# A change to a kernel

A Trainium2 kernel in raw Bass. Each change is traced through the code before it is run; then its result is given, and at the end why.

## The inputs

The reference program's inputs, by name, type and shape:

~~~text
x: float32 [1250, 1024]
src: int32 [20000]
dst: int32 [20000]
L0_gnn_rms_w: float32 [1024]
L0_gnn_W_down: float32 [1024, 256]
L0_gnn_Wl: float32 [256, 256]
L0_gnn_Wr: float32 [256, 256]
L0_gnn_att: float32 [4, 64]
L0_gnn_W_up: float32 [256, 1024]
L0_ffn_w_gate: float32 [352, 1024]
L0_ffn_w_up: float32 [352, 1024]
L0_ffn_w_down: float32 [1024, 352]
~~~

## The kernel

This version passes the check below. Parts that the changes do not touch are left out, as marked.

~~~python
from contextlib import ExitStack
import concourse.bass as bass
from concourse import mybir
N, IN, HID, H, D = 1250, 1024, 256, 4, 64
E, INTER, FP4 = 20000, 352, 16
P = 128
NB = 10
BN = N // NB
TILES = -(-E // P)
STEPS = TILES + NB - 1
PAIRS = STEPS // 2
PADDED = STEPS + 4
FOURS = -(-STEPS // 4)
KC = IN // P
CH = 2 * BN
# ... lines 16 to 21 stand in the diff
EXT = 2 * H + 1
BIG = 1e30
FAR = 5000.0
RING = 4
UP_BANKS = ((3, 4), (1, 2))
DOWN_BANKS = (0, 3)
SPLIT = 112
QCOLS = (P, P, INTER - 2 * P)
MAGIC = 1.5 * 2.0 ** 22
class Chain:
    def __init__(self, engine, semaphore):
        self.engine, self.semaphore, self.base, self.k = engine, semaphore, 0, 0
    def link(self, instruction):
        instruction.then_inc(self.semaphore, 1)
        self.k += 1
        self.engine.wait_ge(self.semaphore, self.base + self.k)
    def enter(self, index, each):
        self.before, self.each = self.base + self.k, each
        self.base, self.k = self.before + index * each, 0
# ... lines 41 to 43 left out
def gnn_ffn(nc, x, xT, src, dst, rms, w_down, w_lr, att, w_up, f_gu, f_down, out, xl_table, gu_table, dn_table):
    fp32, bf16, i32 = mybir.dt.float32, mybir.dt.bfloat16, mybir.dt.int32
    ALU, ACT, AX = mybir.AluOpType, mybir.ActivationFunctionType, mybir.AxisListType
    ctx = ExitStack()
    with ctx:
        def sb(name, shape, dt=fp32):
# ... lines 50 to 57 stand in the diff
            def take(self, *shape, parts=P):
                size = 1
                for n in shape:
# ... lines 61 to 67 stand in the diff
                return view.rearrange(f"p ({' '.join(names)}) -> p {' '.join(names)}",
                                      **{c: n for c, n in zip(names[1:], shape[1:])})
        c0 = Cursor()
        xT_sb = c0.take(KC, N)
        x_rows = c0.take(NB, IN, parts=BN)
        wd_sb = c0.take(KC, HID)
        wlr_sb = c0.take(2, W2)
# ... lines 75 to 98 stand in the diff
        f_y = c1.take(IN, parts=BN)
        f_v = c1.take(IN, parts=BN)
# ... lines 101 to 112 left out
        xr_all = sb("xr_all", [P, NB * PARTS * HID // 2])
        xr_parts = xr_all[0:BN, :].bitcast(bf16).rearrange("p (b a f) -> p b a f", b=NB, a=PARTS)
# ... lines 115 to 127 stand in the diff
        att_row = sb("att_row", [P, HID])
        rms_sb = sb("rms_sb", [P, KC])
        idx = sb("idx", [P, STEPS], i32)
        rel = sb("rel", [P, PADDED])
# ... lines 132 to 138 stand in the diff
        act_msg = sb("act_msg", [P, 2, W2])
        q_max = sb("q_max", [P, NQ])
# ... lines 141 to 146 left out
        r_y = sb("r_y", [BN, NB])
        r_t = sb("r_t", [BN, NB])
        r_half = sb("r_half", [BN, NB])
        neg_mean = sb("neg_mean", [BN, NB])
        shift = neg_mean
        extras = xr_all[:, 0:STEPS * EXT].rearrange("p (s e) -> p s e", e=EXT)
        seg_last = sb("seg_last", [PAIRS, 256])
        node_ext = sb("node_ext", [BN, NB, EXT])
# ... lines 155 to 160 stand in the diff
        thresholds = ty[:, 0:16]
        below = ty[:, 16:32]
        last_block = ty[:, 32:34]
        tile_end = ty[:, 34:36]
# ... lines 165 to 178 stand in the diff
        m_bwd = xp[:, 1024:2048].rearrange("p (h e) -> p h e", h=H)
        m_e = xp[:, 2048:3072].rearrange("p (h e) -> p h e", h=H)
# ... lines 181 to 189 left out
        edges_in, params_in, xT_in, x_in, lr_in, att_in = (
            sem(n) for n in ("edges_in", "params_in", "xT_in", "x_in", "lr_in", "att_in"))
        edges_blank, iotas_done, ones_done, idents_done = (
            sem(n) for n in ("edges_blank", "iotas_done", "ones_done", "idents_done"))
        dve_own = sem("dve_own")
        passed_ready, tile_no_ready, chosen_ready, step_edges_ready, tables_ready = (
# ... lines 196 to 213 stand in the diff
        shifted, exp_in, exp_done, weighted_ready, step_summed = (
            sem(n) for n in ("shifted", "exp_in", "exp_done", "weighted_ready", "step_summed"))
        zeros_done = sem("zeros_done")
        wu_in, weights_back, x_back = sem("wu_in"), sem("weights_back"), sem("x_back")
# ... lines 218 to 222 left out
        gu_ready, gate_read, gu_used, h_rounding_in, h_exact, hq_ready, hq_turned, hq_copied = (
            sem(n) for n in ("gu_ready", "gate_read", "gu_used", "h_rounding_in", "h_exact", "hq_ready", "hq_turned",
                             "hq_copied"))
        down_ready, out_ready, out_stored = sem("down_ready"), sem("out_ready"), sem("out_stored")
# ... lines 227 to 235 stand in the diff
                n = gu_rows(t)
                sp.dma_start(gu_t[:, :, t * P:t * P + n], q_turned[:, :, 0:n]).then_inc(wq_stored, 16)
            else:
                at = (t - FP4_TILES) * 2 * P
                sp.dma_start(dn_table[0:2 * P, at:at + 2 * P].rearrange("(c p) n -> p c n", p=P),
                             q_turned[:, 0:4, :].rearrange("p (c j) n -> p c (j n)", c=2)).then_inc(wq_stored, 16)
                sp.dma_start(dn_table[2 * P:INTER, at:at + 2 * P],
                             q_turned[0:QCOLS[2], 4:6, :].rearrange("p j n -> p (j n)")).then_inc(wq_stored, 16)
        @block.sync
        def _(sp):
            sp.wait_ge(edges_blank, 1)
            for t, edges in enumerate((src, dst)):
                full = E // P - P
                sp.dma_start(edge_i[:, t, 0, :], edges[0:P * P].rearrange("(p e) -> p e", p=P)).then_inc(edges_in, 16)
                sp.dma_start(edge_i[0:full, t, 1, :],
                             edges[P * P:(P + full) * P].rearrange("(p e) -> p e", p=full)).then_inc(edges_in, 16)
                sp.dma_start(edge_i[full:full + 1, t, 1, 0:E % P],
# ... lines 253 to 283 stand in the diff
            sp.dma_start(x1[SPLIT:BN], xv[SPLIT:BN]).then_inc(x_back, 16)
            sp.dma_start(wu_sb, w_up.rearrange("(c p) f -> p c f", p=P)).then_inc(wu_in, 16)
            sp.wait_ge(wq_stored, 16 * WQ_STORES)
            sp.dma_start(gu_sb, gu_table.rearrange("(c p) n -> p c n", p=P)).then_inc(weights_back, 16)
            sp.dma_start(dn_sb[:, 0:2, :], dn_table[0:2 * P].rearrange("(c p) n -> p c n", p=P)).then_inc(weights_back, 16)
# ... lines 289 to 296 left out
        def _(pool):
            nc.gpsimd.iota(count_i[:, :], pattern=[[1, STEPS]], base=0, channel_multiplier=0).then_inc(iotas_done, 1)
            nc.gpsimd.iota(part_i[:, :], pattern=[[P, 2]], base=0, channel_multiplier=1).then_inc(iotas_done, 1)
            nc.gpsimd.iota(slide_i[:, :], pattern=[[1, P + 3]], base=-1, channel_multiplier=-1).then_inc(iotas_done, 1)
            pool.wait_ge(var_ready, 2)
            nc.gpsimd.tensor_tensor(r_y[:, :], r_a[:, :], r_half[:, :], ALU.pow).then_inc(power_ready, 1)
# ... lines 303 to 310 stand in the diff
                    out=gathered[:, s, :], out_offset=None, in_=xl_table[:, :],
                    in_offset=bass.IndirectOffsetOnAxis(ap=idx[:, s:s + 1], axis=0),
# ... lines 313 to 316 left out
        def _(act):
            def exact_below(v, w, t):
                act.wait_ge(q_exact_in, t)
                nc.scalar.activation(w, v, ACT.Copy, scale=1.0 - 2.0 ** -24).then_inc(q_exact, 1)
            def turned_out(t):
                for half in range(2):
                    act.wait_ge(wq_turned, 2 * t + half + 1)
                    if t and half == 0:
                        act.wait_ge(wq_stored, 16 * (t if t <= FP4_TILES else FP4_TILES + 2 * (t - FP4_TILES)))
                    if t < FP4_TILES:
                        n = gu_rows(t)
                        nc.scalar.activation(
                            q_turned[:, 4 * half:4 * half + 4, 0:n],
                            bank[6 + half][:, :].rearrange("p (c n) -> p c n", c=4)[:, :, 0:n], ACT.Copy).then_inc(wq_copied, 1)
                    elif half == 0:
                        nc.scalar.activation(q_turned[:, 0:4, :], bank[6][:, :].rearrange("p (c n) -> p c n", c=4),
                                             ACT.Copy).then_inc(wq_copied, 1)
                    else:
                        nc.scalar.activation(q_turned[0:QCOLS[2], 4:6, :],
                                             bank[7][0:QCOLS[2], 0:2 * P].rearrange("p (c n) -> p c n", c=2),
                                             ACT.Copy).then_inc(wq_copied, 1)
            act.wait_ge(c_ready, 1)
# ... lines 339 to 361 stand in the diff
                                     ACT.Copy).then_inc(onehotT_copied, 1)
            def leaky(g, slot):
                act.wait_ge(msg_added, g + 1)
                nc.scalar.activation(act_msg[:, slot, :], msg[:, slot, :], ACT.Relu, scale=0.8).then_inc(act_ready, 1)
# ... lines 366 to 384 left out
            for n in range(3):
                act.wait_ge(pairs_ready, n + 1)
                if n < 2:
                    nc.scalar.activation(m_e[:, 2 * n:2 * n + 2, :], bank[n][0:PAIRS, :].rearrange("p (h e) -> p h e", h=2),
                                         ACT.Copy).then_inc(pairs_copied, 1)
                else:
# ... lines 391 to 397 stand in the diff
                    act.wait_ge(up_ready, 2 * b - 2)
                nc.scalar.activation(attendedT[:, slot, :, :],
                                     bank[(0, 7)[slot]][:, 0:2 * BN].rearrange("p (c n) -> p c n", c=2),
                                     ACT.Copy).then_inc(attended_copied, 1)
# ... lines 402 to 460 left out
        def _(dve):
# ... lines 462 to 514 left out
            def quantise(y, v, w, m, q, n, width, rounding, exact, count):
                blocks = width // FP4
                def b3(a):
                    return a.rearrange("p (g e) -> p g e", e=FP4)
                def per_block(a):
                    return a[0:n, 0:blocks].unsqueeze(2).broadcast_to([n, blocks, FP4])
                link(nc.vector.tensor_reduce(q_max[0:n, 0:blocks], b3(y), AX.X, ALU.max, apply_absolute_value=True))
                link(nc.vector.tensor_scalar(q_scale[0:n, 0:blocks], q_max[0:n, 0:blocks], 1.0 / 6.0, 1e-12, ALU.mult, ALU.max))
                link(nc.vector.reciprocal(q_max[0:n, 0:blocks], q_scale[0:n, 0:blocks]))
                nc.vector.tensor_tensor(b3(v), b3(y), per_block(q_max), ALU.mult).then_inc(rounding, 1)
                dve.wait_ge(rounding, count)
                link(nc.vector.tensor_scalar(m.bitcast(i32), v.bitcast(i32), 0x7F800000, None, ALU.bitwise_and))
                link(nc.vector.tensor_scalar(m, m, 1.0, MAGIC, ALU.max, ALU.mult))
                dve.wait_ge(exact, count)
                link(nc.vector.tensor_scalar(w.bitcast(i32), w.bitcast(i32), 1, None, ALU.bitwise_or))
                link(nc.vector.tensor_tensor(w, w, m, ALU.add))
# ... lines 531 to 544 stand in the diff
                    link(nc.vector.bn_stats(stats[:, half, :], x_rows[:, b, half * 512:half * 512 + 512]))
                link(nc.vector.bn_aggr(mean_var[:, b, :], stats[:, :, :].rearrange("p a b -> p (a b)")))
            nc.vector.tensor_scalar(r_a[:, :], mean_var[:, :, 1], 1.0 + 1e-6, 1e-11, ALU.mult, ALU.add).then_inc(var_ready, 1)
            nc.vector.tensor_scalar(neg_mean[:, :], mean_var[:, :, 0], -1.0, None, ALU.mult).then_inc(var_ready, 1)
# ... lines 549 to 551 left out
            link(nc.vector.tensor_scalar(r_t[:, :], r_t[:, :], -0.5, 1.5, ALU.mult, ALU.add))
            link(nc.vector.tensor_tensor(r_y[:, :], r_y[:, :], r_t[:, :], ALU.mult))
# ... lines 554 to 583 stand in the diff
                                                   rel[:, bass.ds(2 * g + u, 1)], None, ALU.is_equal)
                done.then_inc(onehot_ready, 1)
            def add_source(g, slot, turn):
# ... lines 587 to 604 stand in the diff
                dve.wait_ge(dve_weighed, g + 1)
                nc.vector.tensor_reduce(score[:, bass.ds(2 * g, 2), :],
                                        act_msg[:, slot, :].rearrange("p (u h d) -> p u h d", u=2, h=H),
                                        AX.X, ALU.add).then_inc(att_done, 1)
# ... lines 609 to 625 left out
            dve.wait_ge(act_ready, PAIRS - 2)
            add_source(PAIRS - 1, 0, 16 * ((PAIRS + 1) // 2))
# ... lines 628 to 635 stand in the diff
            nc.vector.tensor_copy(carry[:, 1:2], seg_pair[:, 255:256]).then_inc(ends_ready, 1)
# ... lines 637 to 679 left out
            dve.wait_ge(max_turned, 1)
# ... lines 681 to 691 stand in the diff
            def weigh_source(g, slot):
# ... lines 693 to 713 stand in the diff
            link(nc.vector.tensor_copy(node_ext[:, :, :], sums))
            own_p = self_rest
            link(nc.vector.tensor_tensor(own_p[:, :, :], node_ext[:, :, H:2 * H],
                                         node_ext[:, :, 2 * H:EXT].broadcast_to([BN, NB, H]), ALU.subtract))
            link(nc.vector.tensor_scalar(own_p[:, :, :], own_p[:, :, :], 1.0, None, ALU.add))
# ... lines 719 to 727 stand in the diff
                                               bank[n][0:BN, :].rearrange("p (b f) -> p b f", b=2), ALU.add)
# ... lines 729 to 804 left out
        def _(pe):
# ... lines 806 to 812 left out
            for t in range(2):
                at = bank[7][:, (t + 1) * STEPS:(t + 2) * STEPS]
                mm(at, edge_f[:, t, 0, :], chosen[:, 0, :], start=True, stop=False)
                last = mm(at, edge_f[0:TILES - P, t, 1, :], chosen[0:TILES - P, 1, :], start=False, stop=True)
            last.then_inc(step_edges_ready, 1)
            pe.wait_ge(wd_ready, 1)
            for half in range(2):
                for k in range(KC):
                    last = mm(bank[4][:, half:half + 1], wd_sb[:, k, half * P:half * P + P], ones[:, 0:1],
                              start=(k == 0), stop=(k == KC - 1))
            last.then_inc(c_ready, 1)
            pe.wait_ge(c_copied, 1)
            pe.wait_ge(lr_in, 16)
# ... lines 826 to 851 stand in the diff
                    for k in range(KC):
                        last = mm(bank[half][:, 0:CH], wd_sb[:, k, half * P:half * P + P],
                                  xT_sb[:, k, bass.ds(c * CH, CH)], start=(k == 0), stop=(k == KC - 1))
# ... lines 855 to 865 stand in the diff
                    last = nc.tensor.transpose(bank[slot][0:BN, u * P // 2:(u + 1) * P // 2].bitcast(bf16),
                                               onehot[:, slot, u, :], ident_bf[:, :])
                last.then_inc(onehotT_ready, 1)
            def target_rows(g, slot, blocks):
                pe.wait_ge(onehotT_copied, g + 1)
                for u in range(2):
                    for a in range(PARTS):
# ... lines 873 to 881 stand in the diff
                return [nc.s_assert_within((word >> (4 * j)) & 15, min_val=0, max_val=NB - 1,
                                           skip_runtime_bounds_check_because="a digit is the number of a block")
                        for j in range(digits_read)]
# ... lines 885 to 887 left out
            blocks = blocks_of(0)
# ... lines 889 to 892 left out
            with pe.Fori(0, (PAIRS - 3) // 2) as i:
                blocks = blocks_of(i + 1)
                for u in range(2):
                    g, slot = 2 * i + 2 + u, u
# ... lines 897 to 908 stand in the diff
                    for u in range(2):
                        last = nc.tensor.transpose(bank[n][0:PAIRS, h * 256 + u * P:h * 256 + u * P + P],
                                                   pairs[:, u, 2 * n + h, :], ident)
                last.then_inc(pairs_ready, 1)
            for u in range(2):
                last = nc.tensor.transpose(bank[2][0:PAIRS, u * P:u * P + P],
# ... lines 915 to 934 left out
            for u in range(2):
                last = nc.tensor.transpose(bank[2][:, u * PAIRS:(u + 1) * PAIRS], seg_last[:, u * P:(u + 1) * P], small)
            last.then_inc(max_turned, 1)
            pe.wait_ge(zeros_done, 1)
            for n in range(6):
                mm(bank[n][:, :], zeros[0:1, 0:P], zeros[0:1, :], start=True, stop=True)
            def sum_step(g, slot, blocks):
# ... lines 942 to 957 stand in the diff
                    last = nc.tensor.transpose(bank[(0, 7)[slot]][:, c * BN:(c + 1) * BN],
                                               attended[:, slot, c * P:(c + 1) * P],
                                               ident[0:BN, 0:BN])
                last.then_inc(attended_turned, 1)
            def project_up(b, slot):
# ... lines 963 to 965 left out
                for half in range(2):
                    for c in range(2):
                        last = mm(bank[UP_BANKS[slot][half]][0:BN, :], attendedT[:, slot, c, :],
# ... lines 969 to 1034 left out
def kernel(x, src, dst, L0_gnn_rms_w, L0_gnn_W_down, L0_gnn_Wl, L0_gnn_Wr, L0_gnn_att, L0_gnn_W_up,
# ... lines 1036 to 1054 left out
    nc = bacc.Bacc("TRN2", target_bir_lowering=False, num_devices=1)
    args = [nc.dram_tensor(name, a.shape, mybir.dt.from_np(a.dtype), kind="ExternalInput").ap()
# ... lines 1057 to 1063 stand in the diff
    result = run_bass_kernel_spmd(nc, [arrays], core_ids=[0])
    return result.results[0]["out"]
~~~

## The check

Each version is built for the chip and then run in the instruction-level simulator with its race detector on. The run must end, and the outputs must be finite and agree with the reference within bounds. A version can fail by a data race, a semaphore race, a deadlock, NaN or inf, wrong values, a read of memory that it has not written, or a refusal by the build. The simulator fills memory that was never written with NaN and refuses most reads of bytes that still belong to an earlier tile.

## Change 1, to the kernel above

~~~diff
--- before.py
+++ after.py
@@ -16,6 +16,7 @@
 CHUNKS = N // CH
 PARTS = 3
 W2 = 2 * HID
+ROW = HID + H
 GU = 2 * INTER
 NQ = IN // FP4
 NQH = INTER // FP4
@@ -50,8 +51,8 @@
             return ctx.enter_context(nc.sbuf_tensor(name, shape, dt))
         def sem(name):
             return ctx.enter_context(nc.semaphore(name))
-        arena = sb("arena", [P, STEPS * HID])
-        gathered = arena[:, :].rearrange("p (s f) -> p s f", f=HID)
+        arena = sb("arena", [P, STEPS * ROW])
+        gathered = arena[:, :].rearrange("p (s f) -> p s f", f=ROW)
         class Cursor:
             def __init__(self, at=0):
                 self.at = at
@@ -61,7 +62,7 @@
                     size *= n
                 view = arena[0:parts, self.at:self.at + size]
                 self.at += size
-                assert self.at <= STEPS * HID
+                assert self.at <= STEPS * ROW
                 if len(shape) == 1:
                     return view
                 names = "abcd"[:len(shape)]
@@ -75,24 +76,30 @@
         hT = c0.take(2, CH)
         cT = c0.take(2, BN)
         cW = c0.take(W2, parts=BN)
-        centred = c0.take(2, W2, parts=BN)
+        centred = c0.take(W2, parts=BN)
         xr_sb = c0.take(NB, HID, parts=BN)
         rest = c0.take(2, HID, parts=BN)
         self_sum = c0.take(2, HID, parts=BN)
-        xl_sb = c0.take(NB, HID, parts=BN)
-        q_in = c0.take(IN)
+        weighed_l = c0.take(2, HID, parts=BN)
+        xl_sb = c0.take(NB, ROW, parts=BN)
+        count_i = c0.take(STEPS).bitcast(i32)
+        slide_i = c0.take(P + 3).bitcast(i32)
+        QUANTISER_AT = STEPS * ROW - 6 * IN - KC * P
+        assert c0.at <= QUANTISER_AT
+        c0 = Cursor(QUANTISER_AT)
+        q_in = c0.take(2, IN)
         q_v = c0.take(IN)
         q_w = c0.take(IN)
         q_m = c0.take(IN)
         q_out = c0.take(IN)
         q_turned = c0.take(KC, P)
         c1 = Cursor()
-        xl_back = c1.take(NB, HID, parts=BN)
+        xl_back = c1.take(NB, ROW, parts=BN)
         gu_sb = c1.take(KC, GU)
         dn_sb = c1.take(3, IN)
         wu_sb = c1.take(2, IN)
         x1 = c1.take(NB, IN, parts=BN)
-        BACK_STEPS = -(-c1.at // HID)
+        BACK_STEPS = -(-c1.at // ROW)
         merged = c1.take(NB, HID, parts=BN)
         attended = c1.take(2, HID, parts=BN)
         attendedT = c1.take(2, 2, BN)
@@ -115,13 +122,11 @@
         self_parts = sb("self_parts", [BN, NB, PARTS, H], bf16)
         self_score = sb("self_score", [BN, NB, H])
         self_rest = sb("self_rest", [BN, NB, H])
-        count_i = c0.take(STEPS).bitcast(i32)
         count_row = sb("count_row", [P, STEPS])
         count_bf = sb("count_bf", [P, P], bf16)
         part_i = sb("part_i", [P, 2], i32)
         part_no = sb("part_no", [P, 2])
         ones = sb("ones", [P, P])
-        slide_i = c0.take(P + 3).bitcast(i32)
         slide = sb("slide", [P, P + 3])
         ident = slide[:, 1:P + 1]
         ident_bf = sb("ident_bf", [P, P], bf16)
@@ -132,7 +137,6 @@
         four_blocks = sb("four_blocks", [1, FOURS], i32)
         seg = sb("seg", [P, STEPS])
         score = sb("score", [P, STEPS, H])
-        dst_self = sb("dst_self", [P, STEPS, H])
         onehot = sb("onehot", [P, 2, 2, BN], bf16)
         onehotT = sb("onehotT", [BN, 2, 2, P], bf16)
         msg = sb("msg", [P, 2, W2])
@@ -155,6 +159,7 @@
         psum = ctx.enter_context(nc.psum_tensor("psum", [P, 8, 512], fp32))
         bank = [psum[:, n, :] for n in range(8)]
         sum_at = psum[:, 0:5, :].rearrange("p a b -> p (a b)")
+        self_at = psum[:, 4:6, :].rearrange("p a b -> p (a b)")
         edge_i = msg[:, 0, :].bitcast(i32).rearrange("p (t g e) -> p t g e", t=2, g=2)
         edge_f = msg[:, 1, :].rearrange("p (t g e) -> p t g e", t=2, g=2)
         ty = act_msg[:, :, :].rearrange("p a b -> p (a b)")
@@ -165,14 +170,13 @@
         passed = ty[:, 40:40 + 2 * STEPS].rearrange("p (g s) -> p g s", g=2)
         tile_no = ty[:, 400:400 + STEPS]
         chosen = ty[:, 600:600 + 2 * STEPS].rearrange("p (g s) -> p g s", g=2)
-        weighted = msg
-        wide_onehot = ty[:, 0:4 * BN].rearrange("p (s u n) -> p s u n", s=2, u=2)
-        zeros = ty[:, 500:1012]
+        wide_onehot = ty[:, 0:8 * BN].rearrange("p (s u n) -> p s u n", s=4, u=2)
+        zeros = msg[:, 0, :]
         digits = ty[0:1, 600:600 + 4 * FOURS]
         digit = digits.rearrange("p (n j) -> p j n", j=4)
         four = ty[0:1, 800:800 + FOURS]
-        inside = dst_self[:, :, 0]
-        inside2 = dst_self[:, :, 1]
+        inside = ty[:, 40:40 + STEPS]
+        inside2 = ty[:, 40 + STEPS:40 + 2 * STEPS]
         xp = xr_all[0:PAIRS, :]
         assert NB * PARTS * HID // 2 >= 3 * H * 256
         m_fwd = xp[:, 0:1024].rearrange("p (h e) -> p h e", h=H)
@@ -196,18 +200,18 @@
             sem(n) for n in ("passed_ready", "tile_no_ready", "chosen_ready", "step_edges_ready", "tables_ready"))
         wd_ready, c_ready, c_copied, cw_ready, cw_copied = (
             sem(n) for n in ("wd_ready", "c_ready", "c_copied", "cw_ready", "cw_copied"))
-        var_ready, power_ready, h_ready, h_copied, lr_ready, centred_ready, lr_scaled, split_done = (
+        var_ready, power_ready, h_ready, h_copied, lr_ready, centred_ready, split_done = (
             sem(n) for n in ("var_ready", "power_ready", "h_ready", "h_copied", "lr_ready", "centred_ready",
-                             "lr_scaled", "split_done"))
+                             "split_done"))
         xl_stored, xl_in = sem("xl_stored"), sem("xl_in")
         wq_in, wq_ready, wq_turned, wq_copied, wq_stored = (
             sem(n) for n in ("wq_in", "wq_ready", "wq_turned", "wq_copied", "wq_stored"))
         q_exact_in, q_exact = sem("q_exact_in"), sem("q_exact")
         gathered_in = [sem(f"gathered_in{r}") for r in range(RING)]
-        dve_weighed, leaked = sem("dve_weighed"), sem("leaked")
-        onehot_ready, onehotT_ready, onehotT_copied, xr_ready, msg_added, selfs_read, act_ready, att_done = (
+        dve_weighed = sem("dve_weighed")
+        onehot_ready, onehotT_ready, onehotT_copied, xr_ready, msg_added, act_ready, att_done = (
             sem(n) for n in ("onehot_ready", "onehotT_ready", "onehotT_copied", "xr_ready", "msg_added",
-                             "selfs_read", "act_ready", "att_done"))
+                             "act_ready", "att_done"))
         scores_ready, pairs_ready, pairs_copied, ends_ready, ends_turned, runs_ready, runs_turned, max_ready, max_turned = (
             sem(n) for n in ("scores_ready", "pairs_ready", "pairs_copied", "ends_ready", "ends_turned",
                              "runs_ready", "runs_turned", "max_ready", "max_turned"))
@@ -227,9 +231,17 @@
         block = ctx.enter_context(nc.Block())
         FP4_TILES = 6
         DN_TILES = 4
+        EARLY_TILES = 3
         def gu_rows(t):
             return P if t < 5 else GU - 5 * P
         WQ_STORES = FP4_TILES + 2 * DN_TILES
+        def load_weights(sp, t):
+            if t < FP4_TILES:
+                n = gu_rows(t)
+                sp.dma_start(q_in[0:n, t % 2, :], f_gu[t * P:t * P + n, :]).then_inc(wq_in, 16)
+            else:
+                sp.dma_start(q_in[:, t % 2, 0:2 * INTER].rearrange("p (j i) -> p j i", j=2),
+                             f_down.rearrange("(t j p) i -> t p j i", j=2, p=P)[t - FP4_TILES]).then_inc(wq_in, 16)
         def store_quantised(sp, t, gu_t):
             sp.wait_ge(wq_copied, 2 * (t + 1))
             if t < FP4_TILES:
@@ -253,31 +265,27 @@
                              edges[(P + full) * P:E].rearrange("(p e) -> p e", p=1)).then_inc(edges_in, 16)
             sp.dma_start(wd_sb, w_down.rearrange("(c p) f -> p c f", p=P)).then_inc(params_in, 16)
             sp.dma_start(rms_sb[:, :], rms).then_inc(params_in, 16)
+            for t in range(2):
+                load_weights(sp, t)
             sp.dma_start(xT_sb, xT.rearrange("(c p) n -> p c n", p=P)).then_inc(xT_in, 16)
             sp.dma_start(wlr_sb, w_lr.rearrange("(c p) f -> p c f", p=P)).then_inc(lr_in, 16)
             xv = x.rearrange("(b p) f -> p b f", p=BN)
             sp.dma_start(x_rows[0:SPLIT], xv[0:SPLIT]).then_inc(x_in, 16)
             sp.dma_start(x_rows[SPLIT:BN], xv[SPLIT:BN]).then_inc(x_in, 16)
             sp.dma_start(att_row[:, :], att.partition_broadcast(P)).then_inc(att_in, 16)
-            dn_v = f_down.rearrange("(t j p) i -> t p j i", j=2, p=P)
-            gu_t = gu_table.rearrange("(c p) n -> p c n", p=P)
-            for t in range(FP4_TILES + DN_TILES):
-                if t:
-                    sp.wait_ge(q_exact_in, t)
-                if t < FP4_TILES:
-                    n = gu_rows(t)
-                    sp.dma_start(q_in[0:n], f_gu[t * P:t * P + n, :]).then_inc(wq_in, 16)
-                else:
-                    sp.dma_start(q_in[:, 0:2 * INTER].rearrange("p (j i) -> p j i", j=2),
-                                 dn_v[t - FP4_TILES]).then_inc(wq_in, 16)
-                if t:
-                    store_quantised(sp, t - 1, gu_t)
-            store_quantised(sp, FP4_TILES + DN_TILES - 1, gu_t)
-            sp.wait_ge(lr_scaled, 2 * NB)
+            def quantise_tiles(tiles):
+                for t in tiles:
+                    store_quantised(sp, t, gu_table.rearrange("(c p) n -> p c n", p=P))
+                    if t + 2 < FP4_TILES + DN_TILES:
+                        sp.wait_ge(q_exact_in, t + 1)
+                        load_weights(sp, t + 2)
+            quantise_tiles(range(EARLY_TILES))
+            sp.wait_ge(split_done, CHUNKS)
             tv = xl_table.rearrange("(b p) f -> p b f", p=BN)
             sp.dma_start(tv[0:SPLIT], xl_sb[0:SPLIT, :, :]).then_inc(xl_stored, 16)
             sp.dma_start(tv[SPLIT:BN], xl_sb[SPLIT:BN, :, :]).then_inc(xl_stored, 16)
-            sp.wait_ge(weighted_ready, BACK_STEPS // 2)
+            quantise_tiles(range(EARLY_TILES, FP4_TILES + DN_TILES))
+            sp.wait_ge(step_summed, -(-BACK_STEPS // 2))
             sp.dma_start(xl_back[0:SPLIT], tv[0:SPLIT]).then_inc(xl_in, 16)
             sp.dma_start(xl_back[SPLIT:BN], tv[SPLIT:BN]).then_inc(xl_in, 16)
             sp.dma_start(x1[0:SPLIT], xv[0:SPLIT]).then_inc(x_back, 16)
@@ -303,8 +311,9 @@
             pool.wait_ge(xl_stored, 32)
             pool.wait_ge(tables_ready, 1)
             pool.wait_ge(split_done, CHUNKS)
-            pool.wait_ge(wq_stored, 16 * WQ_STORES)
             for s in range(STEPS):
+                if s == QUANTISER_AT // ROW:
+                    pool.wait_ge(wq_stored, 16 * WQ_STORES)
                 if s >= RING:
                     pool.wait_ge(gathered_in[s % RING], 16 * (s // RING))
                 nc.gpsimd.indirect_dma_start(
@@ -339,23 +348,18 @@
             nc.scalar.activation(cT, bank[4][:, 0:2].unsqueeze(2).broadcast_to([P, 2, BN]), ACT.Copy).then_inc(c_copied, 1)
             act.wait_ge(cw_ready, 1)
             nc.scalar.activation(cW, bank[5][0:BN, :], ACT.Copy).then_inc(cw_copied, 1)
-            for t in range(FP4_TILES + DN_TILES):
-                n = gu_rows(t) if t < FP4_TILES else P
-                w = IN if t < FP4_TILES else 2 * INTER
-                exact_below(q_v[0:n, 0:w], q_w[0:n, 0:w], t + 1)
-                turned_out(t)
+            def quantise_tiles(tiles):
+                for t in tiles:
+                    n = gu_rows(t) if t < FP4_TILES else P
+                    w = IN if t < FP4_TILES else 2 * INTER
+                    exact_below(q_v[0:n, 0:w], q_w[0:n, 0:w], t + 1)
+                    turned_out(t)
+            quantise_tiles(range(EARLY_TILES))
             with act.Fori(0, CHUNKS) as c:
                 for half in range(2):
                     act.wait_ge(h_ready, 2 * c + half + 1)
                     nc.scalar.activation(hT[:, half, :], bank[half][:, 0:CH], ACT.Copy).then_inc(h_copied, 1)
-                for u in range(2):
-                    act.wait_ge(centred_ready, 2 * c + u + 3)
-                    nc.scalar.activation(xl_sb[:, bass.ds(2 * c + u, 1), :].rearrange("p a f -> p (a f)"),
-                                         centred[:, u, 0:HID], ACT.Copy,
-                                         scale=r_y[:, bass.ds(2 * c + u, 1)]).then_inc(lr_scaled, 1)
-                    nc.scalar.activation(xr_sb[:, bass.ds(2 * c + u, 1), :].rearrange("p a f -> p (a f)"),
-                                         centred[:, u, HID:W2], ACT.Copy,
-                                         scale=r_y[:, bass.ds(2 * c + u, 1)]).then_inc(lr_scaled, 1)
+            quantise_tiles(range(EARLY_TILES, FP4_TILES + DN_TILES))
             def onehots_out(g, slot):
                 nc.scalar.activation(onehotT[:, slot, :, :],
                                      bank[slot][0:BN, 0:P].bitcast(bf16).rearrange("p (u e) -> p u e", u=2),
@@ -391,7 +395,7 @@
                     nc.scalar.activation(seg_pair, bank[2][0:PAIRS, 0:2 * P], ACT.Copy).then_inc(pairs_copied, 1)
             act.wait_ge(exp_in, 1)
             nc.scalar.activation(extras[:, :, 0:H], score[:, :, :], ACT.Exp).then_inc(exp_done, 1)
-            nc.scalar.activation(extras[:, :, H:2 * H], dst_self[:, :, :], ACT.Exp, scale=-1.0).then_inc(exp_done, 1)
+            nc.scalar.activation(extras[:, :, H:2 * H], extras[:, :, H:2 * H], ACT.Exp, scale=-1.0).then_inc(exp_done, 1)
             def attended_out(b, slot):
                 act.wait_ge(attended_turned, b + 1)
                 if not isinstance(b, int):
@@ -531,14 +535,16 @@
                 link(nc.vector.tensor_tensor(w, w, m, ALU.subtract))
                 return nc.vector.tensor_tensor(b3(q), b3(w), per_block(q_scale), ALU.mult)
             Q_LINKS = 8
-            for t in range(FP4_TILES + DN_TILES):
-                n = gu_rows(t) if t < FP4_TILES else P
-                w = IN if t < FP4_TILES else 2 * INTER
-                dve.wait_ge(wq_in, 16 * (t + 1))
-                if t:
-                    dve.wait_ge(wq_turned, 2 * t)
-                quantise(q_in[0:n, 0:w], q_v[0:n, 0:w], q_w[0:n, 0:w], q_m[0:n, 0:w], q_out[0:n, 0:w],
-                         n, w, q_exact_in, q_exact, t + 1).then_inc(wq_ready, 1)
+            def quantise_tiles(tiles):
+                for t in tiles:
+                    n = gu_rows(t) if t < FP4_TILES else P
+                    w = IN if t < FP4_TILES else 2 * INTER
+                    dve.wait_ge(wq_in, 16 * (t + 1))
+                    if t:
+                        dve.wait_ge(wq_turned, 2 * t)
+                    quantise(q_in[0:n, t % 2, 0:w], q_v[0:n, 0:w], q_w[0:n, 0:w], q_m[0:n, 0:w], q_out[0:n, 0:w],
+                             n, w, q_exact_in, q_exact, t + 1).then_inc(wq_ready, 1)
+            quantise_tiles(range(EARLY_TILES))
             dve.wait_ge(x_in, 32)
             for b in range(NB):
                 for half in range(2):
@@ -554,30 +560,42 @@
             dve.wait_ge(cw_copied, 1)
             dve.wait_ge(att_in, 16)
             with dve.Fori(0, CHUNKS) as c:
-                own.enter(c, 8)
-                for u in range(2):
+                own.enter(c, 14)
+                for u in range(2):
+                    block_u = bass.ds(2 * c + u, 1)
                     dve.wait_ge(lr_ready, 2 * c + u + 1)
-                    nc.vector.scalar_tensor_tensor(centred[:, u, :], cW, neg_mean[:, bass.ds(2 * c + u, 1)],
-                                                   bank[2 + u][0:BN, :], ALU.mult, ALU.add).then_inc(centred_ready, 1)
-                dve.wait_ge(lr_scaled, 4 * c + 4)
+                    nc.vector.scalar_tensor_tensor(centred, cW, neg_mean[:, block_u], bank[2 + u][0:BN, :], ALU.mult,
+                                                   ALU.add).then_inc(centred_ready, 1)
+                    dve.wait_ge(centred_ready, 2 * c + u + 3)
+                    link(nc.vector.tensor_scalar(xl_sb[:, block_u, 0:HID].rearrange("p a f -> p (a f)"), centred[:, 0:HID],
+                                                 r_y[:, block_u], None, ALU.mult))
+                    link(nc.vector.tensor_scalar(xr_sb[:, block_u, :].rearrange("p a f -> p (a f)"), centred[:, HID:W2],
+                                                 r_y[:, block_u], None, ALU.mult))
                 two = bass.ds(2 * c, 2)
+                xl_two = xl_sb[:, two, 0:HID]
+                att_two = att_row[0:BN, :].unsqueeze(1).broadcast_to([BN, 2, HID])
+                link(nc.vector.scalar_tensor_tensor(weighed_l, xl_two, 0.2, att_two, ALU.mult, ALU.mult))
+                link(nc.vector.tensor_reduce(xl_sb[:, two, HID:ROW], weighed_l.rearrange("p u (h d) -> p u h d", h=H),
+                                             AX.X, ALU.add))
+                link(nc.vector.tensor_tensor(self_sum, xl_two, xr_sb[:, two, :], ALU.add))
+                link(nc.vector.tensor_scalar(self_sum, self_sum, 0.8, 0.0, ALU.mult, ALU.max))
+                link(nc.vector.tensor_tensor(self_sum, self_sum, att_two, ALU.mult))
+                link(nc.vector.tensor_reduce(self_score[:, two, :], self_sum.rearrange("p u (h d) -> p u h d", h=H), AX.X,
+                                             ALU.add))
                 link(nc.vector.tensor_copy(xr_parts[:, two, 0, :], xr_sb[:, two, :]))
                 link(nc.vector.tensor_tensor(rest, xr_sb[:, two, :], xr_parts[:, two, 0, :], ALU.subtract))
                 link(nc.vector.tensor_copy(xr_parts[:, two, 1, :], rest))
                 link(nc.vector.tensor_tensor(rest, rest, xr_parts[:, two, 1, :], ALU.subtract))
-                link(nc.vector.tensor_copy(xr_parts[:, two, 2, :], rest))
-                link(nc.vector.tensor_tensor(self_sum, xl_sb[:, two, :], xr_sb[:, two, :], ALU.add))
-                link(nc.vector.scalar_tensor_tensor(self_sum, self_sum, 0.2, self_sum, ALU.mult, ALU.max))
-                link(nc.vector.tensor_tensor(self_sum, self_sum, att_row[0:BN, :].unsqueeze(1).broadcast_to([BN, 2, HID]), ALU.mult))
-                nc.vector.tensor_reduce(self_score[:, two, :], self_sum.rearrange("p u (h d) -> p u h d", h=H), AX.X,
-                                        ALU.add).then_inc(split_done, 1)
+                nc.vector.tensor_copy(xr_parts[:, two, 2, :], rest).then_inc(split_done, 1)
                 dve.wait_ge(split_done, c + 1)
             own.leave(CHUNKS)
+            link(nc.vector.tensor_tensor(self_score[:, :, :], self_score[:, :, :], xl_sb[:, :, HID:ROW], ALU.add))
             link(nc.vector.tensor_copy(self_parts[:, :, 0, :], self_score[:, :, :]))
             link(nc.vector.tensor_tensor(self_rest[:, :, :], self_score[:, :, :], self_parts[:, :, 0, :], ALU.subtract))
             link(nc.vector.tensor_copy(self_parts[:, :, 1, :], self_rest[:, :, :]))
             link(nc.vector.tensor_tensor(self_rest[:, :, :], self_rest[:, :, :], self_parts[:, :, 1, :], ALU.subtract))
             nc.vector.tensor_copy(self_parts[:, :, 2, :], self_rest[:, :, :]).then_inc(split_done, 1)
+            quantise_tiles(range(EARLY_TILES, FP4_TILES + DN_TILES))
             def onehots(g, slot):
                 for u in range(2):
                     done = nc.vector.tensor_scalar(onehot[:, slot, u, :], count_bf[:, 0:BN],
@@ -587,18 +605,11 @@
                 dve.wait_ge(xr_ready, g + 1)
                 for u in range(2):
                     dve.wait_ge(gathered_in[(2 * slot + u) % RING], turn)
-                nc.vector.tensor_tensor(msg[:, slot, :], bank[2 + slot][:, :],
-                                        gathered[:, bass.ds(2 * g, 2), :].rearrange("p u f -> p (u f)"),
-                                        ALU.add).then_inc(msg_added, 1)
-                nc.vector.tensor_reduce(
-                    dst_self[:, bass.ds(2 * g, 2), :],
-                    bank[4 + slot][:, 0:2 * PARTS * H].rearrange("p (u a h) -> p u h a", u=2, a=PARTS),
-                    AX.X, ALU.add).then_inc(selfs_read, 1)
+                nc.vector.tensor_tensor(msg[:, slot, :].rearrange("p (u f) -> p u f", u=2),
+                                        bank[2 + slot][:, :].rearrange("p (u f) -> p u f", u=2),
+                                        gathered[:, bass.ds(2 * g, 2), 0:HID], ALU.add).then_inc(msg_added, 1)
             def weigh(g, slot):
                 dve.wait_ge(act_ready, g + 1)
-                nc.vector.scalar_tensor_tensor(act_msg[:, slot, :], msg[:, slot, :], 0.2, act_msg[:, slot, :], ALU.mult,
-                                               ALU.add).then_inc(leaked, 1)
-                dve.wait_ge(leaked, g + 1)
                 nc.vector.tensor_tensor(act_msg[:, slot, :].rearrange("p (u f) -> p u f", u=2),
                                         act_msg[:, slot, :].rearrange("p (u f) -> p u f", u=2),
                                         att_row[:, :].unsqueeze(1).broadcast_to([P, 2, HID]), ALU.mult).then_inc(dve_weighed, 1)
@@ -628,8 +639,13 @@
             weigh(PAIRS - 2, 1)
             weigh(PAIRS - 1, 0)
             dve.wait_ge(att_done, PAIRS)
-            dve.wait_ge(selfs_read, PAIRS)
-            nc.vector.tensor_tensor(score[:, :, :], score[:, :, :], dst_self[:, :, :], ALU.subtract).then_inc(scores_ready, 1)
+            link(nc.vector.tensor_tensor(score[:, :, :], score[:, :, :], gathered[:, :, HID:ROW], ALU.add))
+            dve.wait_ge(xr_ready, PAIRS)
+            in_bank = bank[4].shape[-1] // H
+            for n, (first, last) in enumerate(((0, in_bank), (in_bank, STEPS))):
+                nc.vector.tensor_tensor(score[:, first:last, :], score[:, first:last, :],
+                                        bank[4 + n][:, 0:(last - first) * H].rearrange("p (s h) -> p s h", h=H),
+                                        ALU.subtract).then_inc(scores_ready, 1)
             dve.wait_ge(pairs_copied, 3)
             link(nc.vector.tensor_tensor(same_l[:, 1:], seg_pair[:, 1:], seg_pair[:, 0:255], ALU.is_equal))
             nc.vector.tensor_copy(carry[:, 0:1], seg_pair[:, 0:1])
@@ -681,11 +697,11 @@
             for n in range(2):
                 for h in range(2):
                     link(nc.vector.tensor_copy(
-                        dst_self[:, :, 2 * n + h].rearrange("p (q u) -> p u q", u=2),
+                        extras[:, :, H + 2 * n + h].rearrange("p (q u) -> p u q", u=2),
                         bank[n][:, h * STEPS:(h + 1) * STEPS].rearrange("p (u q) -> p u q", u=2)))
             link(nc.vector.tensor_copy(extras[:, :, 2 * H].rearrange("p (q u) -> p u q", u=2),
                                        bank[2][:, 0:STEPS].rearrange("p (u q) -> p u q", u=2)))
-            nc.vector.tensor_tensor(score[:, :, :], score[:, :, :], dst_self[:, :, :], ALU.subtract).then_inc(exp_in, 1)
+            nc.vector.tensor_tensor(score[:, :, :], score[:, :, :], extras[:, :, H:2 * H], ALU.subtract).then_inc(exp_in, 1)
             dve.wait_ge(exp_done, 2)
             nc.vector.tensor_tensor(extras[:, :, H:2 * H], extras[:, :, H:2 * H],
                                     extras[:, :, 2 * H:EXT].broadcast_to([P, STEPS, H]), ALU.mult).then_inc(shifted, 1)
@@ -693,21 +709,21 @@
                 for u in range(2):
                     nc.vector.tensor_scalar(wide_onehot[:, slot, u, :], count_row[:, 0:BN],
                                             rel[:, bass.ds(2 * g + u, 1)], None, ALU.is_equal)
+                rows = gathered[:, bass.ds(2 * g, 2), 0:HID].rearrange("p u (h d) -> p u h d", h=H)
                 nc.vector.tensor_tensor(
-                    weighted[:, slot, :].rearrange("p (u h d) -> p u h d", u=2, h=H),
-                    gathered[:, bass.ds(2 * g, 2), :].rearrange("p u (h d) -> p u h d", h=H),
-                    extras[:, bass.ds(2 * g, 2), 0:H].unsqueeze(3).broadcast_to([P, 2, H, D]),
+                    rows, rows, extras[:, bass.ds(2 * g, 2), 0:H].unsqueeze(3).broadcast_to([P, 2, H, D]),
                     ALU.mult).then_inc(weighted_ready, 1)
             dve.wait_ge(shifted, 1)
             nc.vector.memset(zeros[0:1, :], 0.0).then_inc(zeros_done, 1)
-            weigh_source(0, 0)
-            weigh_source(1, 1)
-            with dve.Fori(0, (PAIRS - 3) // 2) as i:
-                for u in range(2):
-                    dve.wait_ge(step_summed, 2 * i + u + 1)
-                    weigh_source(2 * i + 2 + u, u)
-            dve.wait_ge(step_summed, PAIRS - 2)
-            weigh_source(PAIRS - 1, 0)
+            for g in range(4):
+                weigh_source(g, g)
+            with dve.Fori(0, PAIRS // 4 - 1) as i:
+                for u in range(4):
+                    dve.wait_ge(step_summed, 4 * i + u + 1)
+                    weigh_source(4 * i + 4 + u, u)
+            for g in range(PAIRS - PAIRS % 4, PAIRS):
+                dve.wait_ge(step_summed, g - 3)
+                weigh_source(g, g % 4)
             dve.wait_ge(step_summed, PAIRS)
             dve.wait_ge(xl_in, 32)
             sums = bank[5][0:BN, 0:NB * EXT].rearrange("p (b e) -> p b e", e=EXT)
@@ -719,9 +735,9 @@
             link(nc.vector.tensor_tensor(self_score[:, :, :], node_ext[:, :, 0:H], own_p[:, :, :], ALU.add))
             link(nc.vector.tensor_scalar(self_score[:, :, :], self_score[:, :, :], 1e-16, None, ALU.add))
             link(nc.vector.reciprocal(self_score[:, :, :], self_score[:, :, :]))
-            link(nc.vector.tensor_tensor(merged.rearrange("p b (h d) -> p (b h) d", h=H),
-                                         xl_back.rearrange("p b (h d) -> p (b h) d", h=H),
-                                         own_p[:, :, :].rearrange("p b h -> p (b h)").unsqueeze(2).broadcast_to([BN, NB * H, D]),
+            link(nc.vector.tensor_tensor(merged.rearrange("p b (h d) -> p b h d", h=H),
+                                         xl_back[:, :, 0:HID].rearrange("p b (h d) -> p b h d", h=H),
+                                         own_p[:, :, :].unsqueeze(3).broadcast_to([BN, NB, H, D]),
                                          ALU.mult))
             for n in range(NB // 2):
                 done = nc.vector.tensor_tensor(merged[:, 2 * n:2 * n + 2, :], merged[:, 2 * n:2 * n + 2, :],
@@ -826,26 +842,28 @@
             for half in range(2):
                 last = mm(bank[5][0:BN, :], cT[:, half, :], wlr_sb[:, half, :], start=(half == 0), stop=(half == 1))
             last.then_inc(cw_ready, 1)
+            def turn_weights(tiles):
+                for t in tiles:
+                    pe.wait_ge(wq_ready, t + 1)
+                    for half in range(2):
+                        if t:
+                            pe.wait_ge(wq_copied, 2 * (t - 1) + half + 1)
+                        if t < FP4_TILES:
+                            n = gu_rows(t)
+                            for c in range(4):
+                                k = 4 * half + c
+                                last = nc.tensor.transpose(bank[6 + half][:, c * P:c * P + n], q_out[0:n, k * P:k * P + P],
+                                                           ident[0:n, 0:n])
+                        else:
+                            for k in range(2) if half == 0 else (2,):
+                                for j in range(2):
+                                    c = 2 * k + j if half == 0 else j
+                                    last = nc.tensor.transpose(
+                                        bank[6 + half][0:QCOLS[k], c * P:c * P + P],
+                                        q_out[:, j * INTER + k * P:j * INTER + k * P + QCOLS[k]], ident)
+                        last.then_inc(wq_turned, 1)
             pe.wait_ge(tables_ready, 1)
-            for t in range(FP4_TILES + DN_TILES):
-                pe.wait_ge(wq_ready, t + 1)
-                for half in range(2):
-                    if t:
-                        pe.wait_ge(wq_copied, 2 * (t - 1) + half + 1)
-                    if t < FP4_TILES:
-                        n = gu_rows(t)
-                        for c in range(4):
-                            k = 4 * half + c
-                            last = nc.tensor.transpose(bank[6 + half][:, c * P:c * P + n], q_out[0:n, k * P:k * P + P],
-                                                       ident[0:n, 0:n])
-                    else:
-                        for k in range(2) if half == 0 else (2,):
-                            for j in range(2):
-                                c = 2 * k + j if half == 0 else j
-                                last = nc.tensor.transpose(
-                                    bank[6 + half][0:QCOLS[k], c * P:c * P + P],
-                                    q_out[:, j * INTER + k * P:j * INTER + k * P + QCOLS[k]], ident)
-                    last.then_inc(wq_turned, 1)
+            turn_weights(range(EARLY_TILES))
             pe.wait_ge(xT_in, 16)
             with pe.Fori(0, CHUNKS) as c:
                 for half in range(2):
@@ -855,11 +873,12 @@
                     last.then_inc(h_ready, 1)
                 pe.wait_ge(h_copied, 2 * c + 2)
                 for u in range(2):
-                    pe.wait_ge(centred_ready, 2 * c + 2)
+                    pe.wait_ge(centred_ready, 2 * c + u + 1)
                     for half in range(2):
                         last = mm(bank[2 + u][0:BN, :], hT[:, half, u * BN:u * BN + BN], wlr_sb[:, half, :],
                                   start=(half == 0), stop=(half == 1))
                     last.then_inc(lr_ready, 1)
+            turn_weights(range(EARLY_TILES, FP4_TILES + DN_TILES))
             def turn_onehots(g, slot):
                 pe.wait_ge(onehot_ready, g + 1)
                 for u in range(2):
@@ -873,9 +892,10 @@
                         mm(bank[2 + slot][:, u * HID:(u + 1) * HID], onehotT[:, slot, u, :],
                            xr_parts[:, bass.ds(blocks[u], 1), a, :].rearrange("p a f -> p (a f)"),
                            start=(a == 0), stop=(a == PARTS - 1))
-                    last = mm(bank[4 + slot][:, u * PARTS * H:(u + 1) * PARTS * H], onehotT[:, slot, u, :],
-                              self_parts[:, bass.ds(blocks[u], 1), :, :].rearrange("p a b h -> p (a b h)"),
-                              start=True, stop=True)
+                    for a in range(PARTS):
+                        last = mm(self_at[:, bass.ds((2 * g + u) * H, H)], onehotT[:, slot, u, :],
+                                  self_parts[:, bass.ds(blocks[u], 1), a, :].rearrange("p a h -> p (a h)"),
+                                  start=(a == 0), stop=(a == PARTS - 1))
                 last.then_inc(xr_ready, 1)
             def blocks_of(n, digits_read=4):
                 word = pe.value_load(four_blocks[0:1, bass.ds(n, 1)], min_val=0, max_val=0x9999)
@@ -897,12 +917,10 @@
                     pe.wait_ge(onehotT_copied, g)
                     turn_onehots(g + 1, 1 - slot)
                     pe.wait_ge(msg_added, g - 1)
-                    pe.wait_ge(selfs_read, g - 1)
                     target_rows(g, slot, blocks[2 * u:2 * u + 2])
             pe.wait_ge(msg_added, PAIRS - 2)
-            pe.wait_ge(selfs_read, PAIRS - 2)
             target_rows(PAIRS - 1, 0, blocks_of(FOURS - 1, 2))
-            pe.wait_ge(scores_ready, 1)
+            pe.wait_ge(scores_ready, 2)
             pairs = score[:, :, :].rearrange("p (q u) h -> p u h q", u=2)
             for n in range(2):
                 for h in range(2):
@@ -942,16 +960,19 @@
                 pe.wait_ge(weighted_ready, g + 1)
                 for u in range(2):
                     mm(sum_at[0:BN, bass.ds(blocks[u] * HID, HID)], wide_onehot[:, slot, u, :],
-                              weighted[:, slot, u * HID:(u + 1) * HID], start=False, stop=True, skip_group_check=True)
+                       gathered[:, bass.ds(2 * g + u, 1), 0:HID].rearrange("p a f -> p (a f)"),
+                       start=False, stop=True, skip_group_check=True)
                     last = mm(bank[5][0:BN, bass.ds(blocks[u] * EXT, EXT)], wide_onehot[:, slot, u, :],
                               extras[:, bass.ds(2 * g + u, 1), :].rearrange("p a e -> p (a e)"),
                               start=False, stop=True, skip_group_check=True)
                 last.then_inc(step_summed, 1)
-            with pe.Fori(0, (PAIRS - 1) // 2) as i:
-                blocks = blocks_of(i)
-                for u in range(2):
-                    sum_step(2 * i + u, u, blocks[2 * u:2 * u + 2])
-            sum_step(PAIRS - 1, 0, blocks_of(FOURS - 1, 2))
+            with pe.Fori(0, PAIRS // 4) as i:
+                blocks = blocks_of(2 * i) + blocks_of(2 * i + 1)
+                for u in range(4):
+                    sum_step(4 * i + u, u, blocks[2 * u:2 * u + 2])
+            blocks = blocks_of(FOURS - 2) + blocks_of(FOURS - 1, 2)
+            for g in range(PAIRS - PAIRS % 4, PAIRS):
+                sum_step(g, g % 4, blocks[2 * (g % 4):2 * (g % 4) + 2])
             def turn_attended(b, slot):
                 pe.wait_ge(attended_ready, b + 1)
                 for c in range(2):
@@ -1057,7 +1078,7 @@
             for name, a in arrays.items()]
     fp32 = mybir.dt.float32
     out = nc.dram_tensor("out", (N, IN), fp32, kind="ExternalOutput").ap()
-    xl_table = nc.dram_tensor("xl_table", (N, HID), fp32, kind="Internal").ap()
+    xl_table = nc.dram_tensor("xl_table", (N, ROW), fp32, kind="Internal").ap()
     gu_table = nc.dram_tensor("gu_table", (IN, GU), fp32, kind="Internal").ap()
     dn_table = nc.dram_tensor("dn_table", (INTER, IN), fp32, kind="Internal").ap()
     gnn_ffn(nc, *args, out, xl_table, gu_table, dn_table)
~~~

### Trace

**1. Hunks, in order.**
- ROW = 260. The arena grows to 166*260 fp32, and `gathered` rows become 260 wide.
- c0: `centred` becomes single, `weighed_l` is new, `xl_sb` is widened, `count_i`/`slide_i` move, the cursor jumps to QUANTISER_AT, and `q_in` is doubled. c1: `xl_back` is widened.
- `dst_self` goes. `self_at` is banks 4-5. `zeros`, `wide_onehot`, `inside` and `inside2` get new homes.
- Semaphores `lr_scaled`, `leaked` and `selfs_read` go.
- SP: `load_weights` with two slots; three tiles early, then the xl store, then the other tiles; `xl_back` waits on `step_summed`.
- Pool: the `wq_stored` wait moves to s == QUANTISER_AT // ROW.
- ACT: split quantiser, no scaling in the chunk loop, in-place Exp.
- DVE: split quantiser, a new chunk loop, `self_score` plus an `xl_sb` tail, scores corrected from `gathered` tails and banks 4-5, in-place weighing four deep.
- PE: split turning, a new `centred_ready` wait, `self_at` matmuls, `sum_step` four deep. `xl_table` gets ROW columns.

**2. Space.** STEPS = 157 + 9 = 166. The arena gains 166*4*4 = 2656 bytes per partition, and the removed `dst_self` was 166*4*4 = 2656 bytes. The total does not move. The first c0 part sums to 10000+10240+2048+1024+500+250+512+512+2560+512+512+512+2600+166+131 = 32079. QUANTISER_AT = 43160-6144-1024 = 35992, so the assert holds. The quantiser takes 2048+4*1024+1024 = 7168 and ends exactly at 43160.

**3. Chunk loop counts.** Links per trip are 4 scalings, 6 for the scores and 4 for the parts, which is 14 and matches `own.enter(c, 14)`. The DVE's `centred_ready, 2 * c + u + 3` implies a base of 2; it is raised in unprinted lines. Given that base, PE's `2 * c + u + 1` is the value after chunk c-1 read bank 2+u: for c=1, u=0 that is 3, reached by c=0, u=0. The bank is free before it is rewritten. `hT` is rewritten after `h_ready` of the next chunk, which PE raises behind the older `lr` matmuls; the Trainium skill's tensor engine page says matmuls start and complete in program order.

**4. Is the new score the same function?** Edge and self scores both drop 0.2*att·xr of the target, and the self score is subtracted per edge, so the term cancels. The values agree.

**5. `self_at`.** The last column is 165*4+4 = 664, and the bank boundary falls at step 128, equal to `in_bank` = 512//4. Each 4-column group runs start, middle, stop back to back, so a later start clearing the bank's bits disturbs no open group. The read follows `dve.wait_ge(xr_ready, PAIRS)`. PE goes on only at `scores_ready, 2`.

**6. Late ring of four.** PAIRS = 83. The loop runs 20 trips, g = 0..79, then 80..82. The DVE waits `step_summed` 4i+u+1 before rewriting one-hot slot u for pair 4i+4+u, which is the right predecessor. The tail waits 77, 78, 79. `blocks_of(40)` plus `blocks_of(41, 2)` gives six digits, enough for three pairs. BACK_STEPS = ceil(23592/260) = 91, so SP waits 46 and steps 0..91 have been consumed before `xl_back` and its followers land.

**7. Weight loads and `wq_in`.** Before the change, SP waited `sp.wait_ge(q_exact_in, t)` before load t, and the DVE raises that only after it has passed `wq_in >= 16*t`. One load was in flight at a time.

Now `for t in range(2): load_weights(sp, t)` issues both loads with nothing between them, each ending in `.then_inc(wq_in, 16)`. The consumer for t=0 is `dve.wait_ge(wq_in, 16 * (t + 1))`, which is 16. Can increments of load 1 supply part of that 16? The Trainium skill's DMA page says each SDMA engine posts its own +1, completion is not FIFO per issuing engine, and two DMAs in flight on one semaphore can let the wait pass before the first has fully landed. Here the counts can mix: 12 engines of load 0 plus 4 of load 1 reach 16, and the DVE reduces rows of `q_in[:, 0, :]` that are not there.

Does any line separate them? `params_in`, `xT_in` and the rest are other semaphores, and SP has no wait before `store_quantised(sp, 0, ...)`.

Middle trip: load 3 is issued after `q_exact_in` 2. That shows load 1 was consumed, but load 2 may still be in flight, so wait 48 for tile 2 can be met with increments of load 3. The two slots keep the buffers apart; the single semaphore does not keep the counts apart. This stays open, and no printed line closes it.

**8. Pool overwriting the arena.** Pool starts gathers after `xl_stored` 32, `tables_ready` and `split_done, CHUNKS` (5). The quantiser region is first touched at s = 35992//260 = 138, where `wq_stored` is awaited; step 137 ends at 35880.

`xl_sb` lies at 29182..31782, steps 112..122. After the fifth `split_done`, the DVE now runs `tensor_tensor(self_score, self_score, xl_sb[:, :, HID:ROW], ADD)`. Pool's wait of 5 does not cover that read; only the sixth increment follows it. Gathers 112..122 wait solely on their own earlier DMAs through `gathered_in`. The read and those writes are therefore unordered, though far apart in time. This is a second fault, of the data-race kind.

**9. Remaining places.** `inside` now shares columns with `passed`; its uses are in lines left out. `zeros` in `msg` is written after the last `msg` read and awaited through `zeros_done`. All engines walk the tiles and chunks in the same order, so no cycle appears.

**10. Weighing.** Two faults stand: the shared `wq_in` with two loads in flight, and the uncovered `xl_sb` tail read. The first is met at the very first weight tile, on every schedule, since both loads are issued unconditionally. The second arises only when gathers 113 to 122 are compared with the DVE's read. The forecast is a semaphore race on `wq_in`, with the data race on `xl_sb` as the alternative if the detector counts the loads as ordered.

Verdict before the run: it fails with a semaphore race (chance of passing: 5 in 100).

### Result

The version failed with a semaphore race.

~~~text
SemaphoreRace: DVE (I-1179) waits for semaphore $130 wq_in >= 16, which can be met by SP (I-61) (incremented it to 16) and also by SP (I-62) (incremented it to 32): on hardware the wait may pass after either.
~~~

## Trying a fix

Step 7 names it: `wq_in >= 16` on the DVE can be met by SP's I-61 or I-62, the two loads issued unseparated. Each `q_in` slot needs its own semaphore and count. Step 8's `xl_sb` read is mended by Pool awaiting the sixth `split_done`.

~~~diff
--- before.py
+++ after.py
@@ -205,6 +205,7 @@
                              "split_done"))
         xl_stored, xl_in = sem("xl_stored"), sem("xl_in")
-        wq_in, wq_ready, wq_turned, wq_copied, wq_stored = (
-            sem(n) for n in ("wq_in", "wq_ready", "wq_turned", "wq_copied", "wq_stored"))
+        wq_in = [sem(f"wq_in{t}") for t in range(2)]
+        wq_ready, wq_turned, wq_copied, wq_stored = (
+            sem(n) for n in ("wq_ready", "wq_turned", "wq_copied", "wq_stored"))
         q_exact_in, q_exact = sem("q_exact_in"), sem("q_exact")
         gathered_in = [sem(f"gathered_in{r}") for r in range(RING)]
@@ -239,8 +240,8 @@
             if t < FP4_TILES:
                 n = gu_rows(t)
-                sp.dma_start(q_in[0:n, t % 2, :], f_gu[t * P:t * P + n, :]).then_inc(wq_in, 16)
+                sp.dma_start(q_in[0:n, t % 2, :], f_gu[t * P:t * P + n, :]).then_inc(wq_in[t % 2], 16)
             else:
                 sp.dma_start(q_in[:, t % 2, 0:2 * INTER].rearrange("p (j i) -> p j i", j=2),
-                             f_down.rearrange("(t j p) i -> t p j i", j=2, p=P)[t - FP4_TILES]).then_inc(wq_in, 16)
+                             f_down.rearrange("(t j p) i -> t p j i", j=2, p=P)[t - FP4_TILES]).then_inc(wq_in[t % 2], 16)
         def store_quantised(sp, t, gu_t):
             sp.wait_ge(wq_copied, 2 * (t + 1))
@@ -311,5 +312,5 @@
             pool.wait_ge(xl_stored, 32)
             pool.wait_ge(tables_ready, 1)
-            pool.wait_ge(split_done, CHUNKS)
+            pool.wait_ge(split_done, CHUNKS + 1)
             for s in range(STEPS):
                 if s == QUANTISER_AT // ROW:
@@ -540,5 +541,5 @@
                     n = gu_rows(t) if t < FP4_TILES else P
                     w = IN if t < FP4_TILES else 2 * INTER
-                    dve.wait_ge(wq_in, 16 * (t + 1))
+                    dve.wait_ge(wq_in[t % 2], 16 * (t // 2 + 1))
                     if t:
                         dve.wait_ge(wq_turned, 2 * t)
~~~

Load `t + 2` follows `q_exact_in` at `t + 1`, which the DVE raises after its wait for load `t`, so each slot's semaphore has one load in flight. Tiles 8 and 9 wait for 80 on their slots. The sixth `split_done` needs nothing from Pool, so no cycle arises. Three semaphores went and one comes. The main risk is a fault hidden so far, such as `inside` over `passed`, whose uses are not printed. Chance of passing: 77 in 100.

The patched version passed the check.

The run confirms that the patched version passes; it was not run on a chip. The patch cures the `wq_in` fault and keeps two loads in flight. No run tested the Pool hunk alone. It also holds back gathers 0 to 111, which do not touch `xl_sb`. The forecast's "needs nothing from Pool" is false: the chunk loop scales by `r_y`, which Pool's `ALU.pow` first writes. That comes before Pool's wait, so no cycle arises.

## Why change 1 failed

The rule is in the Trainium skill's DMA page: a DMA's 16 arrives as separate +1 writes from engines that finish independently, so an intermediate count over two DMAs in flight does not say which has landed. In the earlier kernel each load `t` after the first waited for `q_exact_in` at `t`, so the load before it had landed. The change drops that wait before load 1 and lowers it by one for the later loads, so a chip too could reduce rows that have not arrived, although no chip run shows it (not run).

The trace in hindsight. The forecast before the first run was right, and step 7 decided it. One remark in step 7 is too wide: SP does have `sp.wait_ge(edges_blank, 1)` before `store_quantised(sp, 0, ...)`, but it stands ahead of both loads and does not separate them. Step 8's second fault is real by the printed lines, since only the sixth `split_done` follows the read of the tail of `xl_sb`. The failing run stopped on the other fault and does not show it, and the patched version mends both at once, so its pass does not prove that the second had to be mended.

Step 3 took the base of 2 for `centred_ready` from left-out lines, and step 9 left the uses of `inside` to them. The pass shows no fault at either place.

To carry over. When a change lets a second DMA be issued before the first has been waited for, check whether both increment one semaphore that is awaited at an intermediate count. If they do, give each in-flight slot its own semaphore, wait for the total of both, or issue the second DMA only after the wait for the first. Separate buffers alone do not help.
